# A change to a kernel

A Trainium2 kernel in raw Bass for eight cores. Each change is traced through the code before it is run; then its result is given, and at the end why.

## The inputs

From the reference program:

~~~python
kernel_name = 'mk_recurrent_d1_jaxref_4096_7d2f2f'
def setup_inputs(seed: int = 0):
    np.random.seed(seed)
    _w = jnp.asarray
    def _L0_attn_setup():
        import jax, jax.numpy as jnp
        import numpy as np
        B, T, H, S, F, G = (2, 2048, 4096, 1024, 9984, 6)
        GRAD_ORDER_MIN = 4
        THD = 2.5
        key = jax.random.key(seed)
        ks = jax.random.split(key, 9)
        sc = 0.02
        hidden_states = jax.random.normal(ks[0], (B, T, H), jnp.float32)
        up_w = jax.random.normal(ks[1], (S, H), jnp.float32) * sc
        gate_w = jax.random.normal(ks[2], (S, H), jnp.float32) / np.sqrt(H)
        local_point = jax.random.normal(ks[3], (S,), jnp.float32)
        local_approx_output = jax.random.normal(ks[4], (H, S), jnp.float32) * sc
        fuse_weight = jax.random.normal(ks[5], (H, S, G), jnp.float32) * sc
        discount_factor = jnp.asarray(np.cumsum(np.log(np.arange(1, G + 1, dtype=np.float64))), jnp.float32)
        ffn_gate_w = jax.random.normal(ks[6], (F, H), jnp.float32) * sc
        ffn_up_w = jax.random.normal(ks[7], (F, H), jnp.float32) * sc
        ffn_down_w = jax.random.normal(ks[8], (H, F), jnp.float32) * sc
        return {'hidden_states': hidden_states, 'up_w': up_w, 'gate_w': gate_w, 'local_point': local_point, 'local_approx_output': local_approx_output, 'fuse_weight': fuse_weight, 'discount_factor': discount_factor, 'ffn_gate_w': ffn_gate_w, 'ffn_up_w': ffn_up_w, 'ffn_down_w': ffn_down_w}
    _L0_attn_in = _L0_attn_setup()
    def _L0_ffn_setup():
        import jax, jax.numpy as jnp
        import numpy as np
        MAX_THRESHOLD = 1.0 / 8.0
        SCALING = 32.0 / 16.0
        key = jax.random.key(seed)
        ks = jax.random.split(key, 8)
        B_, S, D, O, E, R = (4, 2048, 4096, 4096, 8, 16)
        sd = 1.0 / np.sqrt(D)
        return {'x': jax.random.normal(ks[0], (B_, S, D), jnp.float32), 'W_base': jax.random.normal(ks[1], (O, D), jnp.float32) * sd, 'b_base': jax.random.normal(ks[2], (O,), jnp.float32) * 0.01, 'W_gate': jax.random.normal(ks[3], (E, D), jnp.float32) * sd, 'W_thr': jax.random.normal(ks[4], (1, D), jnp.float32) * sd, 'b_thr': jax.random.normal(ks[5], (1,), jnp.float32) * 0.01, 'A': jax.random.normal(ks[6], (E, R, D), jnp.float32) * sd, 'B': jax.random.normal(ks[7], (O,), jnp.float32)[None, :, None] * jnp.zeros((E, O, R), jnp.float32) + jax.random.normal(jax.random.fold_in(key, 7), (E, O, R), jnp.float32) * (1.0 / np.sqrt(R))}
    _L0_ffn_in = _L0_ffn_setup()
    _d = {
        "L0_attn_hidden_states": _L0_attn_in["hidden_states"],
        "L0_attn_up_w": _L0_attn_in["up_w"],
        "L0_attn_gate_w": _L0_attn_in["gate_w"],
        "L0_attn_local_point": _L0_attn_in["local_point"],
        "L0_attn_local_approx_output": _L0_attn_in["local_approx_output"],
        "L0_attn_fuse_weight": _L0_attn_in["fuse_weight"],
        "L0_attn_discount_factor": _L0_attn_in["discount_factor"],
        "L0_attn_ffn_gate_w": _L0_attn_in["ffn_gate_w"],
        "L0_attn_ffn_up_w": _L0_attn_in["ffn_up_w"],
        "L0_attn_ffn_down_w": _L0_attn_in["ffn_down_w"],
        "L0_ffn_W_base": _L0_ffn_in["W_base"],
        "L0_ffn_b_base": _L0_ffn_in["b_base"],
        "L0_ffn_W_gate": _L0_ffn_in["W_gate"],
        "L0_ffn_W_thr": _L0_ffn_in["W_thr"],
        "L0_ffn_b_thr": _L0_ffn_in["b_thr"],
        "L0_ffn_A": _L0_ffn_in["A"],
        "L0_ffn_B": _L0_ffn_in["B"],
    }
    _x0 = _d["L0_attn_hidden_states"]
    _d["L0_attn_hidden_states"] = jax.random.normal(jax.random.fold_in(jax.random.key(seed), 1), (4, 4096, 4096), dtype=_x0.dtype)
    del _x0
    return _d
~~~

## The kernel

This version passes the check below. Parts that the changes do not touch are left out, as marked.

~~~python
from contextlib import ExitStack
import numpy as np
import concourse.bass as bass
import concourse.mybir as mybir
from concourse.bass_utils import run_bass_kernel_spmd
F32 = mybir.dt.float32
BF16 = mybir.dt.bfloat16
AF = mybir.ActivationFunctionType
ALU = mybir.AluOpType
AX = mybir.AxisListType
NCORE = 8
H = 4096
EPS = 1e-5
UP = 103
U_MOE = 8
U_D = 9
U_G = 87
NU = 2 * UP
NE = 128
KP = 67
PH = ((0, 17), (17, 17), (34, 17), (51, 16))
PROD_BLK = (0, 1, 2, 3, 4, 5, 6)
DBLK = 8192
EBLK = 8704
BXW = 60928
RAWW = 8704
SW = 2176
X11, W22, Y21, Z12 = 0, 1, 2, 3
SEMS = ("CST", "MST", "MSI", "BTB", "RW0", "RW1", "SQ", "ST", "LA", "LV", "NX", "BS",
        "PR", "SU", "DL", "TP", "AB", "CB", "TS", "KT0", "KT1",
        "HL", "MT", "GT", "MV", "MA", "WT", "WH",
        "K4", "K1", "V3", "F0", "F2", "E1", "C1", "C2", "YR", "ZR", "XR", "WR",
        "GC", "GM", "DC", "DM", "SC", "SM", "OC", "OM", "LC", "LM", "FC", "FM", "PF")
def is8(U):
    return U < NU and U % UP < U_D
def pr(U, p):
    if U < NU:
        tp, u = divmod(U, UP)
        return tp * 730 + (8 * u if u <= U_D else 72 + 7 * (u - U_D)) + p + 1
    return 1460 + 7 * (U - NU) + p + 1
def su(U, i):
    return 5 * (so(U) - 1) + i + 1
def so(U):
    if U < NU:
        tp, u = divmod(U, UP)
        return tp * 94 + u - U_D + 1
    return 188 + U - NU + 1
def rw(U):
    return 16 * (U // 2 + 1)
def npair(U):
    return 16 if U < NU else PH[(U - NU) // 16 % 4][1]
def e_of(U):
    e = U - NU
    return e // 64, e // 16 % 4, e % 16
def final(U):
    return U >= NU and e_of(U)[1] == 3
def fo(U):
    tp, _, h = e_of(U)
    return tp * 16 + h + 1
def tpn(tp, sc, i):
    return 7 * (tp * 4 + sc) + i + 1
def cb(tp, sc, op, i):
    return 2 * (tp * 28 + sc * 7 + op) + i + 1
def kt_b(tp, sc, op):
    return tp * 67 + sc * 7 + op
def kt_d(tp, i):
    return tp * 67 + 28 + i
def stored(kt):
    return 16 * (kt // 2 + 1)
def nx(tp, j):
    return 2 * (tp * 16 + j + 1)
def s_done(tp, kp, h):
    return 16 * (tp * 16 + h + 1) if kp == 0 else 16 * (tp * 32 + (kp - 1) * 16 + h + 1)
def build():
    nc = bass.Bass("TRN2", target_bir_lowering=False)
    EI = dict(kind="ExternalInput")
    x_q = nc.dram_tensor("x_q", [2, 4, 128, 8192], F32, **EI)
    wx = nc.dram_tensor("wx", [UP, 128, 8192], F32, **EI)
    we = nc.dram_tensor("we", [16, 128, KP * 512], F32, **EI)
    btb = nc.dram_tensor("btb", [128, H], F32, **EI)
    cstd = nc.dram_tensor("cstd", [128, 16], F32, **EI)
    mstd = nc.dram_tensor("mstd", [128, 164], F32, **EI)
    indd = nc.dram_tensor("indd", [8, 128], F32, **EI)
    out_d = nc.dram_tensor("out", [2, 16, 128, 2048], F32, kind="ExternalOutput")
    kd = nc.dram_tensor("kd", [2, 4, 7, 128, EBLK], BF16, kind="Internal")
    g_d = nc.dram_tensor("g_d", [2, 16, 128, 2048], F32, kind="Internal")
    s_d = nc.dram_tensor("s_d", [2, 16, 128, 2048], F32, kind="Internal")
    bx = nc.alloc_sbuf_tensor("bx", [128, BXW], BF16)
    raw = nc.alloc_sbuf_tensor("raw", [128, 2 * RAWW], BF16)
    sums = nc.alloc_sbuf_tensor("sums", [128, 5 * SW], BF16)
    misc = nc.alloc_sbuf_tensor("misc", [128, 8464], F32)
    miscb = misc.bitcast(BF16)
    P0 = nc.alloc_psum_tensor("P0", [128, 2048], F32)
    P1 = nc.alloc_psum_tensor("P1", [128, 2048], F32)
    def f(a, n):
        return misc[:, a:a + n]
    def quads(buf0, q, n=1):
        return misc[:, buf0 + q * 512:buf0 + (q + n) * 512]
    CST = 8448
    neglp, eps_c, c_bc = 0, 8, 9
    TILE0 = 2 * 6656
    CROSS0 = 2 * 6144
    DEL, PP, QQ = 0, 2048, 4096
    VA, VB = f(0, 512), f(512, 512)
    SG = 2048
    LG, HH = 1024, 4096
    WTB = miscb[0:8, 2048:3072]
    SMALL = 1536
    WHB = 2 * 5120
    MST = 5632
    GTB = 2048
    STG, SLD, GLD = 1024, 3072, 5120
    ones = sums[:, 2048:2176]
    ident = f(MST, 128)
    ind = miscb[0:8, 2 * (MST + 164):2 * (MST + 164) + 128]
    sq = [miscb[:, k * 1024:(k + 1) * 1024] for k in range(4)]
    l_mean, l_var, l_r = f(2048, 1024), f(3072, 1024), f(5120, 1024)
    m_bf = miscb[:, 8192:9216]
    def cst(c):
        return misc[:, CST + c:CST + c + 1]
    def bias_g(c):
        return misc[:, MST + 128 + c:MST + 129 + c]
    def tile(par, b, n=1):
        if par:
            return bx[:, 57344 + b * 512:57344 + (b + n) * 512]
        return miscb[:, TILE0 + b * 512:TILE0 + (b + n) * 512]
    def tile3(par):
        if par:
            return bass.AP(bx, 57344, [[BXW, 128], [512, 7], [1, 512]])
        return bass.AP(miscb, TILE0, [[16928, 128], [512, 7], [1, 512]])
    def cross(par, q):
        if par:
            return raw[:, q * RAWW + 8192:q * RAWW + 8704]
        return miscb[:, CROSS0 + q * 512:CROSS0 + (q + 1) * 512]
    def cross2(par):
        if par:
            return bass.AP(raw, 8192, [[2 * RAWW, 128], [RAWW, 2], [1, 512]])
        return bass.AP(miscb, CROSS0, [[16928, 128], [512, 2], [1, 512]])
    def two(ap):
        return ap.rearrange("p (a b) -> p a b", a=2)
    def wq(U, q, j):
        o = (U % 2) * RAWW + j * 512 + q * 128
        return raw[:, o:o + 128]
    def wqs(U, q):
        n = npair(U)
        return bass.AP(raw, (U % 2) * RAWW + q * 128, [[2 * RAWW, 128], [512, n], [1, 128]])
    def sm(i, j):
        return sums[:, i * SW + j * 128:i * SW + (j + 1) * 128]
    def sms(i, n):
        return bass.AP(sums, i * SW, [[5 * SW, 128], [128, n], [1, 128]])
    def blk(U, b, j):
        o = b * (DBLK if U < NU else EBLK) + j * 512
        return bx[:, o:o + 512]
    def bxs(b, nb, j, nj):
        return bass.AP(bx, b * DBLK + j * 512, [[BXW, 128], [DBLK, nb], [1, nj * 512]])
    with ExitStack() as ctx:
        sem = {name: ctx.enter_context(nc.semaphore(name)) for name in SEMS}
        XL = [ctx.enter_context(nc.semaphore(f"XL{d}")) for d in range(16)]
        BL = [ctx.enter_context(nc.semaphore(f"BL{b}")) for b in range(7)]
        RW = (sem["RW0"], sem["RW1"])
        KT = (sem["KT0"], sem["KT1"])
        block = ctx.enter_context(nc.Block())
        @block.sync
        def _(sync):
            def store_tile(kt, tp, k):
                sync.wait_ge(sem["TS"], kt + 1)
                sync.dma_start(
                    out=kd[tp, k // 17, :, :, (k % 17) * 512:(k % 17) * 512 + 512].rearrange("b p c -> p b c"),
                    in_=tile3(kt % 2)).then_inc(KT[kt % 2], 16)
            def load_phase(ph, b):
                U = NU + 16 * ph
                sync.wait_ge(sem["PR"], pr(U - 1, b if ph else min(b + 1, 6)))
                if ph == 0 and b == 0:
                    sync.wait_ge(KT[0], stored(132))
                    sync.wait_ge(KT[1], stored(133))
                n = PH[ph % 4][1] * 512
                sync.dma_start(out=bx[:, b * EBLK:b * EBLK + n],
                               in_=kd[ph // 4, ph % 4, b, :, 0:n]).then_inc(BL[b], 16)
            def load_sg(U, part):
                tp, _, h = e_of(U)
                c = 1024 if part == "C" else 0
                sync.wait_ge(sem["S" + part], s_done(tp, 2, h))
                if fo(U) > 1:
                    sync.wait_ge(sem["F" + part], fo(U) - 1)
                sync.dma_start(out=f(SLD + c, 1024), in_=s_d[tp, h, :, c:c + 1024]).then_inc(sem["L" + part], 16)
                sync.dma_start(out=f(GLD + c, 1024), in_=g_d[tp, h, :, c:c + 1024]).then_inc(sem["L" + part], 16)
            sync.dma_start(out=f(CST, 16), in_=cstd[:, :]).then_inc(sem["CST"], 16)
            for tp in range(2):
                for sc in range(4):
                    for op in range(7):
                        store_tile(kt_b(tp, sc, op), tp, op * 4 + sc)
                sync.wait_ge(sem["TP"], tpn(tp, 3, 6))
                sync.wait_ge(sem["CB"], cb(tp, 3, 6, 1))
                sync.dma_start(out=f(MST, 164), in_=mstd[:, :]).then_inc(sem["MST"], 16)
                for i in range(39):
                    if tp == 0 and 2 <= i < 34:
                        tq, j = divmod(i - 2, 16)
                        sync.dma_start(
                            out=out_d[tq, j, :, :].rearrange("p (q c) -> p q c", q=4),
                            in_=x_q[tq, :, :, j * 512:(j + 1) * 512].rearrange("q p c -> p q c")
                        ).then_inc(sem["PF"], 16)
                    store_tile(kt_d(tp, i), tp, 28 + i)
                for j in range(16):
                    U = tp * UP + U_G + j
                    sync.wait_ge(sem["YR"], so(U))
                    sync.wait_ge(sem["ZR"], so(U))
                    sync.dma_start(out=g_d[tp, j, :, 1024:2048], in_=f(GTB + 1024, 1024)).then_inc(sem["GC"], 16)
                    sync.wait_ge(sem["XR"], so(U))
                    sync.wait_ge(sem["WR"], so(U))
                    sync.dma_start(out=g_d[tp, j, :, 0:1024], in_=f(GTB, 1024)).then_inc(sem["GM"], 16)
            for b in range(7):
                load_phase(0, b)
            sync.wait_ge(sem["GC"], 512)
            sync.wait_ge(sem["GM"], 512)
            for e in range(NE):
                U = NU + e
                tp, kp, h = e_of(U)
                last = h == 15 and e + 1 < NE
                nxt = e + 1 < NE and final(U + 1)
                if nxt:
                    load_sg(U + 1, "C")
                if last:
                    for b in range(5):
                        load_phase(e // 16 + 1, b)
                if kp == 0:
                    sync.wait_ge(sem["YR"], so(U))
                    sync.wait_ge(sem["ZR"], so(U))
                    sync.dma_start(out=s_d[tp, h, :, 1024:2048], in_=f(STG + 1024, 1024)).then_inc(sem["DC"], 16)
                if last:
                    for b in range(5, 7):
                        load_phase(e // 16 + 1, b)
                if nxt:
                    load_sg(U + 1, "M")
                if kp == 0:
                    sync.wait_ge(sem["C1"], so(U))
                    sync.wait_ge(sem["C2"], so(U))
                    sync.dma_start(out=s_d[tp, h, :, 0:1024], in_=f(STG, 1024)).then_inc(sem["DM"], 16)
        @block.gpsimd
        def _(gpsimd):
            def load_w(U):
                if U >= NU + NE:
                    return
                if U >= 2:
                    if is8(U - 2):
                        gpsimd.wait_ge(sem["PR"], pr(U - 2, 7))
                    else:
                        gpsimd.wait_ge(sem["PR"], pr(U - 2, 1))
                        gpsimd.wait_ge(sem["SU"], su(U - 2, 4))
                if U < NU:
                    src, n = wx[U % UP, :, :], 8192
                else:
                    tp, kp, h = e_of(U)
                    src, n = we[h, :, PH[kp][0] * 512:(PH[kp][0] + PH[kp][1]) * 512], PH[kp][1] * 512
                o = (U % 2) * RAWW
                gpsimd.dma_start(out=raw[:, o:o + n], in_=src).then_inc(RW[U % 2], 16)
            def load_x(tp, d):
                q, g = 2 * (d // 8) + d % 2, d % 8 // 2
                if tp:
                    gpsimd.wait_ge(sem["PR"], pr(UP - 1, 6 if q >= 2 else 4))
                o = (3 + q) * DBLK + g * 2048
                gpsimd.dma_start(out=bx[:, o:o + 2048],
                                 in_=x_q[tp, q, :, g * 2048:(g + 1) * 2048]).then_inc(XL[d], 16)
            for tp in range(2):
# ... lines 264 to 268 left out
                for u in range(UP):
                    U = tp * UP + u
                    load_w(U + 2)
                    if u == U_D:
                        gpsimd.wait_ge(sem["MST"], 16 * (tp + 1))
                        gpsimd.dma_start(out=ind, in_=indd[:, :]).then_inc(sem["MSI"], 16)
                    if u == U_D + 40:
                        gpsimd.wait_ge(sem["WH"], 2 * (tp + 1))
                        gpsimd.dma_start(out=miscb[:, 2048:4096], in_=btb[:, 0:2048]).then_inc(sem["BTB"], 16)
                        gpsimd.dma_start(out=miscb[:, 8192:10240], in_=btb[:, 2048:4096]).then_inc(sem["BTB"], 16)
                if tp == 0:
                    for d in range(16):
                        load_x(1, d)
            gpsimd.wait_ge(sem["PF"], 512)
            for e in range(NE):
                U = NU + e
                tp, kp, h = e_of(U)
                load_w(U + 2)
                if kp == 1 or kp == 2:
                    gpsimd.wait_ge(sem["YR"], so(U))
                    gpsimd.wait_ge(sem["ZR"], so(U))
                    name = "DC" if kp == 1 else "SC"
                    gpsimd.wait_ge(sem[name], s_done(tp, kp - 1, h))
                    gpsimd.dma_start(out=s_d[tp, h, :, 1024:2048], in_=f(STG + 1024, 1024),
                                     accum_op=ALU.add).then_inc(sem["SC"], 16)
                    gpsimd.wait_ge(sem["C1"], so(U))
                    gpsimd.wait_ge(sem["C2"], so(U))
                    name = "DM" if kp == 1 else "SM"
                    gpsimd.wait_ge(sem[name], s_done(tp, kp - 1, h))
                    gpsimd.dma_start(out=s_d[tp, h, :, 0:1024], in_=f(STG, 1024),
                                     accum_op=ALU.add).then_inc(sem["SM"], 16)
                if kp == 3:
                    gpsimd.wait_ge(sem["FC"], fo(U))
                    gpsimd.dma_start(out=out_d[tp, h, :, 1024:2048], in_=f(STG + 1024, 1024),
                                     accum_op=ALU.add).then_inc(sem["OC"], 16)
                    gpsimd.wait_ge(sem["FM"], fo(U))
                    gpsimd.dma_start(out=out_d[tp, h, :, 0:1024], in_=f(STG, 1024),
                                     accum_op=ALU.add).then_inc(sem["OM"], 16)
            gpsimd.wait_ge(sem["OC"], 512)
            gpsimd.wait_ge(sem["OM"], 512)
        @block.tensor
        def _(tensor):
            def bank(P, q):
                return P[:, q * 512:(q + 1) * 512]
            def product(U, P, q, lhs, b, start):
                n = npair(U)
                if U >= NU and (U - NU) % 16 == 0:
                    tensor.wait_ge(BL[b], 16 * ((U - NU) // 16 + 1))
                for j in range(n):
                    mm = tensor.matmul(bank(P, q), lhs(j), blk(U, b, j), start=start and j == 0,
                                       stop=j == n - 1, skip_group_check=not start)
                mm.then_inc(sem["PR"], 1)
            def seven(U):
                n = so(U)
                tensor.wait_ge(RW[U % 2], rw(U))
                if n > 1:
                    tensor.wait_ge(sem["YR"], n - 1)
                product(U, P0, Y21, lambda j: wq(U, 3, j), 0, True)
                if n > 1:
                    tensor.wait_ge(sem["ZR"], n - 1)
                product(U, P0, Z12, lambda j: wq(U, 0, j), 1, True)
                tensor.wait_ge(sem["SU"], su(U, 0))
                if n > 1:
# ... lines 332 to 334 left out
                tensor.wait_ge(sem["K4"], n)
                product(U, P0, Y21, lambda j: sm(1, j), 3, False)
                tensor.wait_ge(sem["SU"], su(U, 2))
                tensor.wait_ge(sem["V3"], n)
                product(U, P0, Z12, lambda j: sm(2, j), 4, False)
                if U < NU and U % UP >= U_G:
                    g_adds(U, n)
                tensor.wait_ge(sem["SU"], su(U, 3))
                if U < NU and U % UP == U_D:
                    tensor.wait_ge(sem["BS"], 16 * (U // UP + 1))
                tensor.wait_ge(sem["K1"], n)
                product(U, P0, X11, lambda j: sm(3, j), 5, False)
                moe = U < NU and U % UP >= U_G
                if moe:
                    j, tp = U % UP - U_G, U // UP
                    tensor.wait_ge(sem["E1"], n)
                    tensor.matmul(bank(P0, Z12), btile(j), whq(1), start=False, stop=True,
                                  skip_group_check=True)
                tensor.wait_ge(sem["SU"], su(U, 4))
# ... lines 354 to 358 left out
            def btile(c):
                o = 2048 + c * 128 if c < 16 else 8192 + (c - 16) * 128
                return miscb[:, o:o + 128]
            def whq(t):
                return miscb[:, WHB + t * 512:WHB + (t + 1) * 512]
            def g_adds(U, n):
                j, tp = U % UP - U_G, U // UP
                tensor.wait_ge(sem["BTB"], 32 * (tp + 1))
                tensor.wait_ge(sem["F2"], n)
                tensor.matmul(bank(P0, Y21), btile(j + 16), whq(0), start=False, stop=True,
                              skip_group_check=True)
                tensor.wait_ge(sem["K1"], n)
                tensor.matmul(bank(P0, X11), btile(j), whq(0), start=False, stop=True,
                              skip_group_check=True)
            def eight(U, P, by_pair):
                steps = ((X11, 0, 3), (Z12, 0, 6), (Y21, 2, 3), (W22, 2, 6),
                         (X11, 1, 5), (Z12, 1, 4), (Y21, 3, 5), (W22, 3, 4))
                tensor.wait_ge(RW[U % 2], rw(U))
                if by_pair:
                    for j in range(16):
                        tensor.wait_ge(sem["NX"], nx(U // UP, j))
                        for p, (q, w, b) in enumerate(steps):
                            mm = tensor.matmul(bank(P, q), wq(U, w, j), blk(U, b, j), start=p < 4 and j == 0,
                                               stop=p >= 4 and j == 15)
                            if j == 15:
                                mm.then_inc(sem["PR"], 1)
# ... lines 385 to 387 left out
            for tp in range(2):
# ... lines 389 to 405 left out
                for sc in range(4):
                    U = tp * UP + 2 * sc
# ... lines 408 to 422 left out
                for u in range(U_D, U_G):
                    seven(tp * UP + u)
                    if u == U_D + 3:
                        tensor.wait_ge(sem["HL"], 4 * (tp + 1))
                        tensor.wait_ge(sem["MST"], 16 * (tp + 1))
                        for t in range(8):
                            mm = tensor.transpose(P1[:, t * 12:t * 12 + 9],
                                                  misc[0:9, LG + t * 128:LG + (t + 1) * 128], ident[0:9, 0:9])
                        mm.then_inc(sem["MT"], 1)
                    if u == U_D + 5:
# ... lines 433 to 450 left out
        def _(vector):
            def bank(P, q, n=1):
                return P[:, q * 512:(q + n) * 512]
            def wsum(U, i):
                if U >= NU + NE:
                    return
                n = npair(U)
                if i == 0:
                    vector.wait_ge(RW[U % 2], rw(U))
                a, b, op = ((0, 3, ALU.add), (2, 3, ALU.add), (0, 1, ALU.add),
                            (1, 3, ALU.subtract), (2, 0, ALU.subtract))[i]
                if not is8(U - 1):
                    vector.wait_ge(sem["PR"], pr(U - 1, 2 + i))
                vector.tensor_tensor(sms(i, n), wqs(U, a), wqs(U, b), op).then_inc(sem["SU"], 1)
            def tile_sums(kt):
                par = kt % 2
                vector.tensor_tensor(two(tile(par, 0, 2)), cross2(par), two(tile(par, 3, 2)), ALU.subtract)
                vector.tensor_tensor(tile(par, 2), tile(par, 3), tile(par, 4), ALU.add)
                vector.tensor_tensor(tile(par, 5), cross(par, 0), tile(par, 4), ALU.add)
                vector.tensor_tensor(tile(par, 6), cross(par, 1), tile(par, 3), ALU.add).then_inc(sem["TS"], 1)
            def power_sums(tp, sc, op):
                vector.wait_ge(sem["CB"], cb(tp, sc, op, 1))
                tile_sums(kt_b(tp, sc, op))
            def powers(tp, sc):
                d, P, Q = f(DEL, 2048), f(PP, 2048), f(QQ, 2048)
                U = tp * UP + 2 * sc
# ... lines 477 to 507 left out
            def sgq(q, n=1):
                return quads(SG, q, n)
            def seven(U):
                n, fin = so(U), final(U)
                down = U >= NU
                up = (not down) and U_D <= U % UP < U_G and (U % UP - U_D) % 2 == 1
                ahead = U + 1 if U + 1 != UP else NU + NE
                kt = kt_d(U // UP, (U % UP - U_D) // 2) if up else 0
                par = kt % 2
                vector.wait_ge(sem["PR"], pr(U, 1))
                vector.wait_ge(sem["K4"], n)
                vector.tensor_tensor(VA, bank(P0, Z12), VA, ALU.add).then_inc(sem["V3"], 1)
                wsum(ahead, 0)
                vector.wait_ge(sem["V3"], n)
                vector.wait_ge(sem["K1"], n)
                vector.tensor_tensor(VB, VB, VA, ALU.add).then_inc(sem["F0"], 1)
                vector.wait_ge(sem["PR"], pr(U, 3))
                vector.wait_ge(sem["F0"], n)
                vector.tensor_tensor(VB, VB, bank(P0, Y21), ALU.subtract).then_inc(sem["F2"], 1)
                if up:
                    vector.wait_ge(sem["YR"], n - 1)
                    vector.tensor_tensor(cross(par, 0), bank(P0, Y21), sgq(2), ALU.mult).then_inc(sem["YR"], 1)
                if fin:
                    vector.wait_ge(sem["LC"], 32 * fo(U))
                    if fo(U) % 16 == 1:
                        vector.wait_ge(sem["SC"], s_done(e_of(U)[0], 2, 15))
                    else:
                        vector.wait_ge(sem["OC"], 16 * (fo(U) - 1))
                    vector.tensor_tensor(quads(STG, 2), bank(P0, Y21), quads(SLD, 2), ALU.add).then_inc(sem["YR"], 1)
                wsum(ahead, 1)
                vector.wait_ge(sem["PR"], pr(U, 4))
                vector.tensor_tensor(VA, VA, bank(P0, Z12), ALU.subtract).then_inc(sem["E1"], 1)
                if up:
                    vector.wait_ge(sem["ZR"], n - 1)
                    vector.tensor_tensor(cross(par, 1), bank(P0, Z12), sgq(3), ALU.mult).then_inc(sem["ZR"], 1)
                if fin:
                    vector.tensor_tensor(quads(STG, 3), bank(P0, Z12), quads(SLD, 3), ALU.add).then_inc(sem["ZR"], 1)
                    vector.wait_ge(sem["YR"], n)
                    vector.wait_ge(sem["ZR"], n)
                    vector.tensor_tensor(quads(STG, 2, 2), quads(STG, 2, 2), quads(GLD, 2, 2),
                                         ALU.mult).then_inc(sem["FC"], 1)
                wsum(ahead, 2)
                vector.wait_ge(sem["PR"], pr(U, 5))
                vector.wait_ge(sem["E1"], n)
                if down and not fin:
                    if U > NU:
                        stage_free(U, "M")
                    vector.tensor_tensor(quads(STG, 0), bank(P0, X11), VA, ALU.add).then_inc(sem["C1"], 1)
                else:
                    vector.tensor_tensor(VA, bank(P0, X11), VA, ALU.add).then_inc(sem["C1"], 1)
                if up:
                    vector.wait_ge(sem["C1"], n)
                    if kt >= 2:
                        vector.wait_ge(KT[par], stored(kt - 2))
                    vector.tensor_tensor(tile(par, 3), VA, sgq(0), ALU.mult).then_inc(sem["XR"], 1)
                if fin:
                    vector.wait_ge(sem["LM"], 32 * fo(U))
                    vector.wait_ge(sem["C1"], n)
                    stage_free(U, "M")
                    vector.tensor_tensor(quads(STG, 0), VA, quads(SLD, 0), ALU.add).then_inc(sem["XR"], 1)
                wsum(ahead, 3)
                vector.wait_ge(sem["PR"], pr(U, 6))
                vector.wait_ge(sem["F2"], n)
                if down and not fin:
                    vector.tensor_tensor(quads(STG, 1), bank(P0, W22), VB, ALU.add).then_inc(sem["C2"], 1)
                else:
                    vector.tensor_tensor(VB, bank(P0, W22), VB, ALU.add).then_inc(sem["C2"], 1)
                if up:
                    vector.wait_ge(sem["C2"], n)
                    vector.tensor_tensor(tile(par, 4), VB, sgq(1), ALU.mult).then_inc(sem["WR"], 1)
                    vector.wait_ge(sem["WR"], n)
                    vector.wait_ge(sem["XR"], n)
                    vector.wait_ge(sem["YR"], n)
                    vector.wait_ge(sem["ZR"], n)
                    tile_sums(kt)
                if fin:
                    vector.wait_ge(sem["C2"], n)
                    vector.tensor_tensor(quads(STG, 1), VB, quads(SLD, 1), ALU.add).then_inc(sem["WR"], 1)
                    vector.wait_ge(sem["WR"], 188 + fo(U))
                    vector.tensor_tensor(quads(STG, 0, 2), quads(STG, 0, 2), quads(GLD, 0, 2),
                                         ALU.mult).then_inc(sem["FM"], 1)
                wsum(ahead, 4)
            def stage_free(U, part):
                tp, kp, h = e_of(U - 1)
                if kp == 3:
                    vector.wait_ge(sem["O" + part], 16 * fo(U - 1))
                else:
                    name = ("S" if kp else "D") + part
                    vector.wait_ge(sem[name], s_done(tp, kp, h))
            def softmax(tp):
                o = SMALL
                def bc(a):
                    return bass.AP(misc, a, [[8464, 128], [1, 8], [0, 8]])
                def m3(a):
                    return bass.AP(misc, a, [[8464, 128], [8, 8], [1, 8]])
                gt = bass.AP(misc, o, [[8464, 128], [9, 8], [1, 8]])
                ex, wt = m3(o + 96), m3(o + 160)
                mx, ws, rws, sg, mk = o + 224, o + 232, o + 240, o + 248, o + 256
                n0, a0 = 12 * tp, 3 * tp
                vector.wait_ge(sem["MA"], a0 + 1)
                vector.reduce_max(f(mx, 8), gt, axis=AX.X).then_inc(sem["MV"], 1)
# ... lines 609 to 617 left out
                vector.wait_ge(sem["MV"], n0 + 5)
                vector.scalar_tensor_tensor(ex, bc(sg), -0.125, ex, ALU.mult, ALU.add).then_inc(sem["MV"], 1)
                vector.wait_ge(sem["MV"], n0 + 6)
                vector.tensor_scalar_max(ex, ex, 0.0).then_inc(sem["MV"], 1)
# ... lines 622 to 625 left out
                vector.wait_ge(sem["MV"], n0 + 9)
                vector.tensor_tensor(f(ws, 8), f(ws, 8), f(mk, 8), ALU.add).then_inc(sem["MV"], 1)
                vector.wait_ge(sem["MV"], n0 + 10)
                vector.reciprocal(f(rws, 8), f(ws, 8)).then_inc(sem["MV"], 1)
                vector.wait_ge(sem["MV"], n0 + 11)
                vector.tensor_tensor(wt, ex, bc(rws), ALU.mult).then_inc(sem["MV"], 1)
            for tp in range(2):
# ... lines 633 to 656 left out
                for q in range(4):
                    vector.tensor_tensor(bxs(2, 1, 4 * q, 4), bxs(3, 1, 4 * q, 4), bxs(4, 1, 4 * q, 4),
                                         ALU.add).then_inc(sem["BS"], 1)
                for sc in range(4):
                    powers(tp, sc)
                vector.wait_ge(sem["PR"], pr(tp * UP + U_MOE, 7))
                for q in range(4):
                    vector.tensor_tensor(bxs(5, 1, 4 * q, 4), bxs(5, 1, 4 * q, 4), bxs(4, 1, 4 * q, 4),
                                         ALU.add).then_inc(sem["BS"], 1)
                for q in range(4):
                    vector.tensor_tensor(bxs(6, 1, 4 * q, 4), bxs(6, 1, 4 * q, 4), bxs(3, 1, 4 * q, 4),
                                         ALU.add).then_inc(sem["BS"], 1)
                for u in range(U_D, UP):
                    seven(tp * UP + u)
# ... lines 671 to 681 left out
        def _(scalar):
            def bank(P, q, n=1):
                return P[:, q * 512:(q + n) * 512]
            def cast(tp, sc, op):
                kt = kt_b(tp, sc, op)
                par = kt % 2
                src = (P0, f(PP, 2048), f(QQ, 2048))[0 if op == 0 else 2 - op % 2]
                kw = dict(scale=cst(c_bc + op - 1)) if op else {}
                scalar.wait_ge(sem["TP"], tpn(tp, sc, (0, 0, 1, 2, 3, 5, 6)[op]))
                if kt >= 2:
                    scalar.wait_ge(KT[par], stored(kt - 2))
                scalar.activation(tile(par, 3, 2), src[:, 0:1024], AF.Copy, **kw).then_inc(sem["CB"], 1)
                if kt >= 2:
                    scalar.wait_ge(sem["TS"], kt - 1)
                scalar.activation(cross2(par), two(src[:, 1024:2048]), AF.Copy, **kw).then_inc(sem["CB"], 1)
            def seven(U):
                n, u, tp = so(U), U % UP, U // UP
                down = U >= NU
                scalar.wait_ge(sem["PR"], pr(U, 0))
                if down and U > NU:
                    va_free(U - 1)
                elif n > 1:
                    scalar.wait_ge(sem["XR"], n - 1)
                scalar.activation(VA, bank(P0, Y21), AF.Copy).then_inc(sem["K4"], 1)
                scalar.wait_ge(sem["PR"], pr(U, 2))
                if down and U > NU:
                    vb_free(U - 1)
                elif n > 1:
                    scalar.wait_ge(sem["WR"], n - 1)
                scalar.activation(VB, bank(P0, X11), AF.Copy).then_inc(sem["K1"], 1)
                if down:
                    if not final(U):
                        scalar.wait_ge(sem["F2"], n)
                        if U > NU:
                            stage_free(U)
                        else:
                            scalar.wait_ge(sem["GC"], 512)
                            scalar.wait_ge(sem["GM"], 512)
                        scalar.activation(quads(STG, 2), bank(P0, Y21), AF.Copy).then_inc(sem["YR"], 1)
                        scalar.wait_ge(sem["E1"], n)
                        scalar.activation(quads(STG, 3), bank(P0, Z12), AF.Copy).then_inc(sem["ZR"], 1)
                elif u >= U_G:
                    j = u - U_G
# ... lines 725 to 728 left out
                    if k:
                        scalar.wait_ge(sem["GC"], 16 * k)
                    scalar.activation(quads(GTB, 2), bank(P0, Y21), AF.Silu,
                                      bias=bias_g(j + 16)).then_inc(sem["YR"], 1)
                    scalar.wait_ge(sem["C1"], n)
                    if k:
                        scalar.wait_ge(sem["GM"], 16 * k)
                    scalar.activation(quads(GTB, 0), VA, AF.Silu, bias=bias_g(j)).then_inc(sem["XR"], 1)
                    scalar.wait_ge(sem["PR"], pr(U, 6))
                    scalar.activation(quads(GTB, 3), bank(P0, Z12), AF.Silu, bias=bias_g(j)).then_inc(sem["ZR"], 1)
                    scalar.wait_ge(sem["C2"], n)
                    scalar.activation(quads(GTB, 1), VB, AF.Silu, bias=bias_g(j + 16)).then_inc(sem["WR"], 1)
                elif (u - U_D) % 2 == 0:
                    scalar.wait_ge(sem["F2"], n)
                    if n > 1:
                        scalar.wait_ge(sem["YR"], n - 1)
                    scalar.activation(quads(SG, 2), bank(P0, Y21), AF.Silu).then_inc(sem["YR"], 1)
                    scalar.wait_ge(sem["E1"], n)
                    if n > 1:
                        scalar.wait_ge(sem["ZR"], n - 1)
                    scalar.activation(quads(SG, 3), bank(P0, Z12), AF.Silu).then_inc(sem["ZR"], 1)
                    scalar.wait_ge(sem["C1"], n)
                    scalar.activation(quads(SG, 0), VA, AF.Silu).then_inc(sem["XR"], 1)
                    scalar.wait_ge(sem["C2"], n)
                    scalar.activation(quads(SG, 1), VB, AF.Silu).then_inc(sem["WR"], 1)
            def va_free(U):
                if final(U):
                    scalar.wait_ge(sem["XR"], 188 + fo(U))
                else:
                    scalar.wait_ge(sem["C1"], so(U))
            def vb_free(U):
                if final(U):
                    scalar.wait_ge(sem["WR"], 188 + fo(U))
                else:
                    scalar.wait_ge(sem["C2"], so(U))
            def stage_free(U):
                tp, kp, h = e_of(U - 1)
                if kp == 3:
                    scalar.wait_ge(sem["OC"], 16 * fo(U - 1))
                else:
                    name = "SC" if kp else "DC"
                    scalar.wait_ge(sem[name], s_done(tp, kp, h))
            scalar.wait_ge(sem["CST"], 16)
            scalar.activation(f(CST + c_bc, 6), f(CST + c_bc, 6), AF.Exp, scale=-1.0).then_inc(sem["LA"], 1)
            for tp in range(2):
                if tp:
                    for name in ("XR", "YR", "ZR", "WR"):
                        scalar.wait_ge(sem[name], so(UP - 1))
                    scalar.wait_ge(sem["GC"], 256)
                    scalar.wait_ge(sem["GM"], 256)
                for ht in range(32):
                    m, j = divmod(ht, 16)
                    if j % 4 == 0:
                        for t in range(2):
# ... lines 783 to 792 left out
                for sc in range(4):
                    U = tp * UP + 2 * sc
                    if sc:
                        scalar.wait_ge(sem["TP"], tpn(tp, sc - 1, 6))
                    for p, q in ((4, X11), (5, Z12), (6, Y21), (7, W22)):
                        scalar.wait_ge(sem["PR"], pr(U, p))
                        scalar.activation(quads(DEL, q), bank(P1, q), AF.Identity,
                                          bias=cst(neglp + (sc if q in (X11, Z12) else sc + 4))).then_inc(sem["DL"], 1)
                    for op in range(5):
                        cast(tp, sc, op)
# ... lines 803 to 807 left out
                U = tp * UP + U_MOE
# ... lines 809 to 811 left out
                scalar.wait_ge(sem["PR"], pr(U, 5))
                scalar.activation(f(HH + 512, 512), bank(P1, Z12), AF.Copy).then_inc(sem["HL"], 1)
                scalar.wait_ge(sem["PR"], pr(U, 6))
                scalar.activation(misc[0:9, LG:LG + 512], P1[0:9, 1024:1536], AF.Copy).then_inc(sem["HL"], 1)
                scalar.wait_ge(sem["PR"], pr(U, 7))
                scalar.activation(misc[0:9, LG + 512:LG + 1024], P1[0:9, 512:1024], AF.Copy).then_inc(sem["HL"], 1)
                for u in range(U_D, UP):
                    seven(tp * UP + u)
# ... lines 820 to 854 left out
    def units(w):
        m, k = w.shape[0] // 256, w.shape[1] // 256
        return w.reshape(2, m, 128, 2, k, 128).transpose(1, 5, 4, 0, 3, 2).reshape(m, 128, k * 512)
# ... lines 858 to 892 left out
def kernel(**inputs):
    shared, xq = host_prep(inputs)
    nc = build()
    in_maps = [dict(shared, x_q=xq[c]) for c in range(NCORE)]
    res = run_bass_kernel_spmd(nc, in_maps, core_ids=list(range(NCORE)))
    out = np.empty((NCORE, 2, 2, 512, 2, 16, 128), np.float32)
    for c in range(NCORE):
        oc = np.asarray(res.results[c]["out"], np.float32).reshape(2, 16, 128, 4, 512)
        for q, (fh, th) in enumerate(((0, 0), (1, 1), (1, 0), (0, 1))):
            out[c, :, th, :, fh] = oc[:, :, :, q, :].transpose(0, 3, 1, 2)
    return out.reshape(4, 4096, 4096)
~~~

## The check

Each version is built for the chip and then run in the instruction-level simulator with its race detector on. The run must end, and the outputs must be finite and agree with the reference within bounds. A version can fail by a data race, a semaphore race, a deadlock, NaN or inf, wrong values, a read of memory that it has not written, or a refusal by the build. The simulator fills memory that was never written with NaN and refuses most reads of bytes that still belong to an earlier tile. The race detector takes semaphore waits and drains, with what follows from them, as order. Queue order serves between TensorE's matmuls and transposes, except in the row-tile case below; on another engine it does not order a compute instruction's write after an earlier compute instruction's read, whatever the distance. It also counts as data races, when nothing orders them, two engines on one PSUM bank and 32-partition quadrant, reads included; two matmuls from different row tiles of one tiling mode into one bank and quadrant; and two Pool instructions in which different Q7 cores both read or both write the same 16 partitions, the cores being counted from each operand's start partition. A wait on an engine's compute instruction covers its earlier compute instructions. Most reads of SBUF or PSUM bytes last written under another tensor's name are refused, padding included.

## Change 1, to the kernel above

~~~diff
--- before.py
+++ after.py
@@ -30,7 +30,7 @@
         "PR", "SU", "DL", "TP", "AB", "CB", "TS", "KT0", "KT1",
         "HL", "MT", "GT", "MV", "MA", "WT", "WH",
         "K4", "K1", "V3", "F0", "F2", "E1", "C1", "C2", "YR", "ZR", "XR", "WR",
-        "GC", "GM", "DC", "DM", "SC", "SM", "OC", "OM", "LC", "LM", "FC", "FM", "PF")
+        "GC", "GM", "DC", "DM", "SC", "SM", "OC", "OM", "LSC0", "LSM0", "LSC1", "LSM1", "LGC", "LGM", "FC", "FM", "PF")
 def is8(U):
     return U < NU and U % UP < U_D
 def pr(U, p):
@@ -110,6 +110,8 @@
     MST = 5632
     GTB = 2048
     STG, SLD, GLD = 1024, 3072, 5120
+    def res(U):
+        return STG if e_of(U)[2] % 2 else SLD
     ones = sums[:, 2048:2176]
     ident = f(MST, 128)
     ind = miscb[0:8, 2 * (MST + 164):2 * (MST + 164) + 128]
@@ -176,14 +178,19 @@
                 n = PH[ph % 4][1] * 512
                 sync.dma_start(out=bx[:, b * EBLK:b * EBLK + n],
                                in_=kd[ph // 4, ph % 4, b, :, 0:n]).then_inc(BL[b], 16)
-            def load_sg(U, part):
+            def load_s(U, part):
                 tp, _, h = e_of(U)
                 c = 1024 if part == "C" else 0
-                sync.wait_ge(sem["S" + part], s_done(tp, 2, h))
+                sync.wait_ge(sem["S" + part], s_done(tp, 2, h if h != 1 else 15))
+                if fo(U) > 2 and h != 1:
+                    sync.wait_ge(sem["O" + part], 16 * (fo(U) - 2))
+                sync.dma_start(out=f(res(U) + c, 1024), in_=s_d[tp, h, :, c:c + 1024]).then_inc(sem["LS" + part + str(h % 2)], 16)
+            def load_g(U, part):
+                tp, _, h = e_of(U)
+                c = 1024 if part == "C" else 0
                 if fo(U) > 1:
                     sync.wait_ge(sem["F" + part], fo(U) - 1)
-                sync.dma_start(out=f(SLD + c, 1024), in_=s_d[tp, h, :, c:c + 1024]).then_inc(sem["L" + part], 16)
-                sync.dma_start(out=f(GLD + c, 1024), in_=g_d[tp, h, :, c:c + 1024]).then_inc(sem["L" + part], 16)
+                sync.dma_start(out=f(GLD + c, 1024), in_=g_d[tp, h, :, c:c + 1024]).then_inc(sem["LG" + part], 16)
             sync.dma_start(out=f(CST, 16), in_=cstd[:, :]).then_inc(sem["CST"], 16)
             for tp in range(2):
                 for sc in range(4):
@@ -218,7 +225,9 @@
                 last = h == 15 and e + 1 < NE
                 nxt = e + 1 < NE and final(U + 1)
                 if nxt:
-                    load_sg(U + 1, "C")
+                    load_s(U + 1, "C")
+                    load_s(U + 1, "M")
+                    load_g(U + 1, "C")
                 if last:
                     for b in range(5):
                         load_phase(e // 16 + 1, b)
@@ -230,7 +239,7 @@
                     for b in range(5, 7):
                         load_phase(e // 16 + 1, b)
                 if nxt:
-                    load_sg(U + 1, "M")
+                    load_g(U + 1, "M")
                 if kp == 0:
                     sync.wait_ge(sem["C1"], so(U))
                     sync.wait_ge(sem["C2"], so(U))
@@ -299,10 +308,10 @@
                                      accum_op=ALU.add).then_inc(sem["SM"], 16)
                 if kp == 3:
                     gpsimd.wait_ge(sem["FC"], fo(U))
-                    gpsimd.dma_start(out=out_d[tp, h, :, 1024:2048], in_=f(STG + 1024, 1024),
+                    gpsimd.dma_start(out=out_d[tp, h, :, 1024:2048], in_=f(res(U) + 1024, 1024),
                                      accum_op=ALU.add).then_inc(sem["OC"], 16)
                     gpsimd.wait_ge(sem["FM"], fo(U))
-                    gpsimd.dma_start(out=out_d[tp, h, :, 0:1024], in_=f(STG, 1024),
+                    gpsimd.dma_start(out=out_d[tp, h, :, 0:1024], in_=f(res(U), 1024),
                                      accum_op=ALU.add).then_inc(sem["OM"], 16)
             gpsimd.wait_ge(sem["OC"], 512)
             gpsimd.wait_ge(sem["OM"], 512)
@@ -528,12 +537,10 @@
                     vector.wait_ge(sem["YR"], n - 1)
                     vector.tensor_tensor(cross(par, 0), bank(P0, Y21), sgq(2), ALU.mult).then_inc(sem["YR"], 1)
                 if fin:
-                    vector.wait_ge(sem["LC"], 32 * fo(U))
-                    if fo(U) % 16 == 1:
-                        vector.wait_ge(sem["SC"], s_done(e_of(U)[0], 2, 15))
-                    else:
-                        vector.wait_ge(sem["OC"], 16 * (fo(U) - 1))
-                    vector.tensor_tensor(quads(STG, 2), bank(P0, Y21), quads(SLD, 2), ALU.add).then_inc(sem["YR"], 1)
+                    name = "LSC1" if e_of(U)[2] % 2 else "LSC0"
+                    vector.wait_ge(sem[name], 16 * ((fo(U) + 1) // 2))
+                    vector.tensor_tensor(quads(res(U), 2), bank(P0, Y21), quads(res(U), 2),
+                                         ALU.add).then_inc(sem["YR"], 1)
                 wsum(ahead, 1)
                 vector.wait_ge(sem["PR"], pr(U, 4))
                 vector.tensor_tensor(VA, VA, bank(P0, Z12), ALU.subtract).then_inc(sem["E1"], 1)
@@ -541,10 +548,12 @@
                     vector.wait_ge(sem["ZR"], n - 1)
                     vector.tensor_tensor(cross(par, 1), bank(P0, Z12), sgq(3), ALU.mult).then_inc(sem["ZR"], 1)
                 if fin:
-                    vector.tensor_tensor(quads(STG, 3), bank(P0, Z12), quads(SLD, 3), ALU.add).then_inc(sem["ZR"], 1)
+                    vector.tensor_tensor(quads(res(U), 3), bank(P0, Z12), quads(res(U), 3),
+                                         ALU.add).then_inc(sem["ZR"], 1)
+                    vector.wait_ge(sem["LGC"], 16 * fo(U))
                     vector.wait_ge(sem["YR"], n)
                     vector.wait_ge(sem["ZR"], n)
-                    vector.tensor_tensor(quads(STG, 2, 2), quads(STG, 2, 2), quads(GLD, 2, 2),
+                    vector.tensor_tensor(quads(res(U), 2, 2), quads(res(U), 2, 2), quads(GLD, 2, 2),
                                          ALU.mult).then_inc(sem["FC"], 1)
                 wsum(ahead, 2)
                 vector.wait_ge(sem["PR"], pr(U, 5))
@@ -561,10 +570,10 @@
                         vector.wait_ge(KT[par], stored(kt - 2))
                     vector.tensor_tensor(tile(par, 3), VA, sgq(0), ALU.mult).then_inc(sem["XR"], 1)
                 if fin:
-                    vector.wait_ge(sem["LM"], 32 * fo(U))
+                    name = "LSM1" if e_of(U)[2] % 2 else "LSM0"
+                    vector.wait_ge(sem[name], 16 * ((fo(U) + 1) // 2))
                     vector.wait_ge(sem["C1"], n)
-                    stage_free(U, "M")
-                    vector.tensor_tensor(quads(STG, 0), VA, quads(SLD, 0), ALU.add).then_inc(sem["XR"], 1)
+                    vector.tensor_tensor(quads(res(U), 0), VA, quads(res(U), 0), ALU.add).then_inc(sem["XR"], 1)
                 wsum(ahead, 3)
                 vector.wait_ge(sem["PR"], pr(U, 6))
                 vector.wait_ge(sem["F2"], n)
@@ -582,9 +591,10 @@
                     tile_sums(kt)
                 if fin:
                     vector.wait_ge(sem["C2"], n)
-                    vector.tensor_tensor(quads(STG, 1), VB, quads(SLD, 1), ALU.add).then_inc(sem["WR"], 1)
+                    vector.tensor_tensor(quads(res(U), 1), VB, quads(res(U), 1), ALU.add).then_inc(sem["WR"], 1)
+                    vector.wait_ge(sem["LGM"], 16 * fo(U))
                     vector.wait_ge(sem["WR"], 188 + fo(U))
-                    vector.tensor_tensor(quads(STG, 0, 2), quads(STG, 0, 2), quads(GLD, 0, 2),
+                    vector.tensor_tensor(quads(res(U), 0, 2), quads(res(U), 0, 2), quads(GLD, 0, 2),
                                          ALU.mult).then_inc(sem["FM"], 1)
                 wsum(ahead, 4)
             def stage_free(U, part):
~~~

### Trace

1. The hunks, in order.
 - SEMS: LC and LM go; LSC0, LSM0, LSC1, LSM1, LGC and LGM come.
 - `res(U)`: STG (misc 1024..3072) for odd h, SLD (3072..5120) for even h.
 - `load_sg` splits into `load_s` (s_d into `res(U)`, waits S and sometimes O) and `load_g` (g_d into GLD, waits F).
 - Sync loop: both `load_s` halves and `load_g` C open the trip; `load_g` M comes later.
 - Pool: the accumulating stores to `out_d` read `res(U)`.
 - Vector, final units: the sums and products work in place in `res(U)`. They wait on the new semaphores, and the waits on SC/OC and `stage_free(U, "M")` are removed.

2. Names and counts. The old LC and LM have no printed user left. The list grows by four to 57, plus 16 XL and 7 BL, 80 in all, under the 256 that the Trainium skill gives per core. No memory is added. The operands stay SBUF fp32 plus one PSUM bank for Vector, and the DMAs touch only SBUF and DRAM. All are legal.

3. Parity arithmetic. Vector waits for `16 * ((fo(U) + 1) // 2)`. For fo=1 (h=0) that is LSC0>=16; fo=2 gives LSC1>=16; fo=3 gives LSC0>=32; fo=16 gives LSC1>=128. For tp=1, fo=17 gives LSC0>=144 (eight earlier even loads plus one) and fo=18 gives LSC1>=144. The counts agree.

4. Can two loads on LSC0 be in flight together? The load for fo=3 is behind `sync.wait_ge(sem["O" + part], 16 * (fo(U) - 2))`, and any OC increment follows FC>=1, which Vector raises only after LSC0>=16. So the load for fo=3 comes after the first was consumed. LSM0 goes the same way through FM. LGC and LGM are serialised by `sem["F" + part], fo(U) - 1`. These four closures hold.

5. First use of each buffer.
 - h=0, e=47: `load_s` waits SC and SM for s_done(0,2,0)=16*17=272, so s_d row 0 is complete. SLD overlaps the btb tiles (misc 4096..5120), but those were last read in U<NU, and SC follows Vector and TensorE work far past that.
 - h=1, e=48: the target is STG, staged until kp=2, h=15. The wait is for s_done(0,2,15)=16*32=512, which means the last accumulating read of STG is done. This also covers s_d row 1.
 - tp=1, h=0: OC>=16*15, the store of fo=15, which is the last even user of SLD. tp=1, h=1: SC>=s_done(1,2,15).
 The bytes are written before they are read.

6. The removed Vector waits. The SC or OC wait protected STG against the preceding store. Vector now writes `res(U)` only after the LS load, which itself waited. At e=64 `stage_free` still asks OC>=16*16 before STG is staged again. By count, the protection exists.

7. Deadlock? At e=48 sync waits for SC=512 and SM=512, which Pool reaches in its trip e=47 from YR, ZR, C1 and C2 of that unit. None of those needs a later sync item. `load_g` for h=1 C then waits FC>=1, needing LSC0, issued at e=47, and LGC, issued there too. `load_g` M waits FM>=1; LGM for h=0 was issued at the end of e=47. At e=49 `load_s` waits OC>=16 and OM>=16, raised by Pool after FC and FM 1. At e=47 the loads come before `load_phase`, and their S counts are already in the past of unit e=46 or earlier. No cycle appears.

8. Now the meaning of OC>=16 at e=49. Before the change, Vector waited `sem["OC"], 16 * (fo(U) - 1)` before writing STG for fo, so FC=fo, and hence the store of fo, could come only after the store of fo-1 had completed. OC stores were never in flight in pairs. Does anything still serialise them?

9. Run it. Pool at e=48: wait FC>=1, issue store A (SLD, OC); wait FM>=1, issue the OM store. At e=49: `load_w`, which waits on PR and SU, then `gpsimd.wait_ge(sem["FC"], 2)` and store B (STG, OC). What does FC=2 need? Vector for h=1 needs LSC1>=16 (load issued at sync e=48 after SC=512), LGC>=32 (load after FC>=1), YR and ZR. None of these waits on OC or on completion of store A. Store B can therefore be issued while A is still running.

10. Meanwhile sync at e=49 executes `load_s` for h=2 C: `wait_ge(sem["OC"], 16)`. It needs store A. Is B held until this wait has passed? B needs the h=1 loads, issued at e=48, ahead of this wait in sync's order, and nothing from e=49 on. `load_g` for h=1 M waits FM>=1, which also does not hold B. So the wait and both stores' increments are unordered: OC can reach 16 from part of A's sixteen engine increments and part of B's.

11. Could one queue order the completions? The Trainium skill, in its DMA page, says that SDMA engines finish independently and that two DMAs in flight on one semaphore can satisfy the earlier count before the earlier one has landed; it asks for one semaphore per in-flight slot. Pool issue order does not close this. The change gave the LS loads parity semaphores but left OC and OM single.

12. OM is the same. Store A' follows FM 1 and store B' follows FM 2. FM=2 needs LSM1, LGM>=32 and WR, and the old `stage_free(U, "M")` wait on OM is gone from the final branch. `wait_ge(sem["OM"], 16)` at e=49 can be met by a mix.

13. Middle trip, fo=9: the load waits OC>=112 for store 7 while store 8 is issuable on FC>=8, which needs only the loads of fo=8. The fault repeats. Store 9 cannot join: it needs this load. Last trip fo=16: OC>=224 with store 15 free. The final waits for 512 count everything and are sound, as is the 256 at e=64.

14. The consequence of an early pass is that `load_s` overwrites SLD while store A still reads it, a data race behind the same fault. When completions happen in issue order in simulated time, values stay right, so wrong numbers are not the expected first sign.

15. Weighing. Buffer first uses, parity counts and queue cycles close. What does not close is the intermediate wait on OC (and OM) with two accumulating stores in flight, present from e=49 by the program's dependency structure rather than by timing. The SBUF overwrite comes only through that wait. The forecast is a semaphore race on OC, a data race on SLD being the second reading. The partly omitted code does not touch these waits.

Verdict before the run: it fails with a semaphore race (chance of passing: 12 in 100).

### Result

The version failed with a semaphore race.

~~~text
SemaphoreRace: Pool (I-2239) increments semaphore 146:OC from 16 to 32 and is not ordered after SP (I-716)'s wait for it >= 16, which can be met by Pool (I-2232) (incremented it to 16) and also by this update: on hardware the wait may pass after either.
~~~

## Trying a fix

Steps 8 to 12 found this fault: SP I-716 is the `load_s` wait for OC>=16, Pool I-2232 store A and I-2239 store B, which raises OC to 32. Each store must be issued after its predecessor's full count, on OM too; Pool can wait without holding Vector.

~~~diff
--- before.py
+++ after.py
@@ -309,7 +309,11 @@
                 if kp == 3:
                     gpsimd.wait_ge(sem["FC"], fo(U))
+                    if fo(U) > 1:
+                        gpsimd.wait_ge(sem["OC"], 16 * (fo(U) - 1))
                     gpsimd.dma_start(out=out_d[tp, h, :, 1024:2048], in_=f(res(U) + 1024, 1024),
                                      accum_op=ALU.add).then_inc(sem["OC"], 16)
                     gpsimd.wait_ge(sem["FM"], fo(U))
+                    if fo(U) > 1:
+                        gpsimd.wait_ge(sem["OM"], 16 * (fo(U) - 1))
                     gpsimd.dma_start(out=out_d[tp, h, :, 0:1024], in_=f(res(U), 1024),
                                      accum_op=ALU.add).then_inc(sem["OM"], 16)
~~~

Store B now follows all increments that OC>=16 counts, so it cannot help to meet SP's wait; OM closes alike. Alternate buffers and Vector's in-place work remain. Each new wait concerns a store already issued, whose completion needs no later Pool item, so no cycle arises. Totals stay 512 and 256 at e=64. The remaining risk is a hidden race in the new loads or in left-out lines, which looks small. Chance of passing: 90 in 100.

The patched version passed the check.

The pass bears out the shared counter: each increment on OC or OM now follows the full earlier count. The patch cures the fault but adds more order than needed, giving up overlap between stores from different buffers; it was not run on a chip. "Each store must" is too strong: with one semaphore per buffer it is not needed, and with a single one a store ordered after SP's wait for the earlier count would be safe as well. "Without holding Vector" is too strong: the next trip's `load_w(U + 2)` queues behind Pool's wait, and a later `wsum` needs that load. The OM hunk had no run alone.

## Why change 1 failed

Before the change, Vector's wait `sem["OC"], 16 * (fo(U) - 1)` and `stage_free(U, "M")` kept the next store behind the previous one's completion. The deciding rule, from the Trainium skill's DMA page, is that two DMAs in flight sharing a semaphore can fill an earlier count. An increment left uncounted is safe when ordered after the wait or after the increments counted.

By that page the values on a chip could come out wrong. Not run.

The trace in hindsight. The forecast before the first run was right, and for the real cause. Steps 8 to 10 decided it, and step 11 gave the rule. The first result settles OC at 16; OM (step 12) and the later trips (step 13) follow from the same code but are not named by the message.

Step 11's remedy of one semaphore per slot is not the one tried. The patched version keeps single OC and OM and orders the increments, which also closes the SLD overwrite of step 14, since `load_s` then starts only after the full count of the store that read its buffer.

Step 15's "partly omitted code does not touch these waits" rested on lines left out.

To carry over. When a change double-buffers a store by removing the waits that kept one DMA in flight, check each intermediate wait on the store's semaphore: can the next store's increments reach the count? Use one semaphore per in-flight slot, as the DMA page asks, or order the next store after that wait, or after the full count of the previous store, which costs their overlap.
